# A change to a kernel

A Trainium2 kernel in raw Bass for eight cores. Each change is traced through the code before it is run; then its result is given, and at the end why.

## The inputs

From the reference program:

~~~python
kernel_name = 'mk_vit_tower_postln_d1_tok_img256_r4_b70ae5'
~~~

The reference program's inputs, by name, type and shape, before any split over the cores:

~~~text
x: float32 [128, 64, 64, 3]
L0_tok_fc0_w: float32 [3, 32]
L0_tok_fc0_b: float32 [32]
L0_tok_sw0: float32 [32, 32, 20, 20]
L0_tok_cw0: float32 [32, 32]
L0_tok_cb0: float32 [32]
L0_tok_sw1: float32 [32, 32, 20, 20]
L0_tok_cw1: float32 [32, 32]
L0_tok_cb1: float32 [32]
L0_tok_sw2: float32 [32, 32, 20, 20]
L0_tok_cw2: float32 [32, 32]
L0_tok_cb2: float32 [32]
L0_tok_sw3: float32 [32, 32, 20, 20]
L0_tok_cw3: float32 [32, 32]
L0_tok_cb3: float32 [32]
L0_tok_fc1_w: float32 [32, 64]
L0_tok_fc1_b: float32 [64]
L0_tok_fc2_w: float32 [64, 1]
L0_tok_fc2_b: float32 [1]
L0_attn_Wk: float32 [64, 64]
L0_attn_Wv: float32 [64, 64]
L0_attn_Wr: float32 [64, 64]
L0_attn_Wo: float32 [64, 64]
L0_attn_Wk_ffn: float32 [64, 256]
L0_attn_Wv_ffn: float32 [256, 64]
L0_attn_Wr_ffn: float32 [64, 64]
L0_attn_g1: float32 [64]
L0_attn_b1: float32 [64]
L0_attn_g2: float32 [64]
L0_attn_b2: float32 [64]
L0_attn_spatial_decay: float32 [64]
L0_attn_spatial_first: float32 [64]
L0_ffn_W1: float32 [64, 256]
L0_ffn_b1: float32 [256]
L0_ffn_Wg: float32 [256, 8]
L0_ffn_bg: float32 [8]
L0_ffn_Wd: float32 [8, 256, 64]
L0_ffn_bd: float32 [8, 64]
~~~

## The kernel

This version passes the check below. Parts that the changes do not touch are left out, as marked.

~~~python
from contextlib import ExitStack
import numpy as np
import concourse.bass as bass
from concourse import mybir
F32 = mybir.dt.float32
ALU = mybir.AluOpType
ACT = mybir.ActivationFunctionType
AX = mybir.AxisListType
B, HW, CH, MODES, LAYERS = 128, 64, 32, 20, 4
G = 16
CORES = B // G
PAIRS, QUADS = G // 2, G // 4
J = 4
OCTS = PAIRS // J
OCT = 2 * HW * HW
KR = 2 * MODES
HID, E = 256, 8
T64, CT = HW, HW
TOK, TILES = G * HW // 2, G * HW // 128
TAIL_W = (("ident", 128), ("wk", 128), ("wv", 128), ("wr", 128), ("wo", 128), ("wr_f", 128), ("wk_f", 2 * HID), ("w1", 2 * HID),
          ("wv_f", 2 * CT), ("wg", 2 * E), ("wd", 2 * E * CT), ("b1m", 2), ("bd", TOK), ("bg", TILES * E), ("rank", TILES * E),
          ("g1", 1), ("b1", 1), ("g2", 1), ("b2", 1), ("decay", 1), ("first", 1), ("eps", 1))
TAIL_WORDS = sum(words for name, words in TAIL_W)
NEG = -1e38
FC2_COLS = 15 + 32
FC = 128 + FC2_COLS
W_MODES = list(range(0, MODES, 2)) + list(range(1, MODES, 2))
def dft_tables():
    k, n = np.arange(MODES), np.arange(HW)
    ang = 2 * np.pi * np.outer(n, k) / HW
    cos, sin = np.cos(ang) / 8, np.sin(ang) / 8
    over_w = np.zeros((J, HW // 2, 2, 2, MODES // 2, 2, 2))
    over_h = np.zeros((2, HW, 4 * KR))
    h6 = over_h.reshape(2, HW, 2, 2, MODES, 2)
    back_h = np.zeros((128, 2, HW))
    rows = back_h[:2 * KR].reshape(2, 4, 2, 5, 2, HW)
    back_w = np.zeros((128, 2, HW))
    twice = np.where(k == 0, 1.0, 2.0)[:, None]
    for i in range(2):
        h6[i, :, 0, 0, :, i], h6[i, :, 0, 1, :, i] = cos, -sin
        h6[i, :, 1, 0, :, i], h6[i, :, 1, 1, :, i] = sin, cos
        rows[0, :, i, :, i], rows[1, :, i, :, i] = cos.T.reshape(4, 5, HW), -sin.T.reshape(4, 5, HW)
        back_w[64 * i:64 * i + MODES, i], back_w[64 * i + 32:64 * i + 32 + MODES, i] = (twice * cos.T)[W_MODES], (-twice * sin.T)[W_MODES]
    for i in range(J):
        for odd in range(2):
            over_w[i, :, odd, 0, :, i // 2, i % 2], over_w[i, :, odd, 1, :, i // 2, i % 2] = cos[:32, odd::2], -sin[:32, odd::2]
    real = back_h.reshape(128, 128)
    imag = np.zeros((128, 128))
    imag[:KR], imag[KR:2 * KR] = -real[KR:2 * KR], real[:KR]
    return {"t_over_w": over_w.reshape(128, J * KR), "t_over_h": over_h.reshape(128, 4 * KR),
            "t_back_h": np.concatenate([real, imag], axis=1),
            "t_back_w": back_w.reshape(128, 128),
            "t_quads": np.repeat(np.eye(4), CH, axis=0)}
def build(nc, t, out):
    with ExitStack() as ctx:
        def sem(name):
            return ctx.enter_context(nc.semaphore(name))
        MODE_WORDS = CH // 2 * KR * G + 2 * 5 * MODES * CH
        fc0_w = ctx.enter_context(nc.sbuf_tensor("fc0_parts", [128, 256], F32))[:, :]
        WORDS = 53208 - 256 - MODE_WORDS
        arena = ctx.enter_context(nc.sbuf_tensor("arena", [128, WORDS], F32))
        with nc.sbuf_tensor("modes", [128, MODE_WORDS], F32) as modes:
            pass
        parts = ctx.enter_context(nc.sbuf_tensor("parts", [128, MODE_WORDS], F32))
        ps = ctx.enter_context(nc.psum_tensor("ps", [128, 8, 512], F32))
        top = [0]
        def take(n):
            top[0] += n
            assert top[0] <= WORDS, top
            return arena[:, top[0] - n:top[0]]
        over_w, over_h, back_h, back_w = take(J * KR), take(4 * KR), take(256), take(128)
        cwb = take(129)
        cw, cb = cwb[:, 0:128], cwb[:, 128:129]
        biases = take(3)
        fc0_b, fc1_b, fc2_b = (biases[:, i:i + 1] for i in range(3))
        x = take(OCTS * OCT)
        TW = 4096
        T = [take(TW), take(TW)]
        F2 = T[0]
        gel = [T[0][:, 1024 * i:1024 * i + 1024] for i in range(4)]
        Xt = take(3 * 1280 + 256)
        Z = arena[:, top[0] - 8192:top[0]]
        xin = [Z[:, 4096 * o:4096 * o + 4096] for o in range(OCTS)]
        VR = 128
        VROWS = 2 * MODES * CH + 32
        Y = modes[:, 0:CH // 2 * KR * G]
        V = [Y[:, VROWS * qd:VROWS * qd + VROWS] for qd in range(QUADS)]
        SW = 5 * 8 * CH
        stage = take(SW)
        stage_last = Y[:, 6656:6656 + SW]
        SF = 5 * MODES * CH
        S = modes[:, MODE_WORDS - 2 * SF:MODE_WORDS - SF]
        W = [take(8 * 128) for a in range(5)] + [Y[:, a * 1024:(a + 1) * 1024] for a in range(5)]
        W_ALL = arena[:, top[0] - 5 * 1024:top[0]]
        fc0_raw, fc_raw = modes[:, MODE_WORDS - 256:MODE_WORDS], S[:, 0:FC]
        ht = S[:, 512:1024]
        fc2_w = fc_raw[:, 128:FC]
        fc1_w = fc_raw[:, 0:128]
        x0_parts = [parts[:, i:i + 512] for i in (8192, 8704, 9216, 9728, 7168, 7680)]
        halves = [modes[:, MODE_WORDS - 2 * SF + 1024 * i:MODE_WORDS - 2 * SF + 1024 * i + 1024] for i in range(6)]
        quads = take(4)
        idle = W[0][:, 0:512]
        zero = take(1)
        X0_PARTS = (0, 1, 2, 3, 4, 5, 6, 7, 14, 15)
        X_PIECES = [(0, 1024 * i, 1024 * i + 1024) for i in range(4)] + [(1, 0, 2048), (1, 2048, 3072), (1, 3072, 4096)]
        NCONST = 4
        consts, biases_loaded, quads_loaded, layer_w = (sem(n) for n in ("consts", "biases_loaded", "quads_loaded", "layer_w"))
        gated = sem("gated")
        xin_loaded = [sem(f"xin_loaded{i}") for i in range(len(X_PIECES))]
        fc0_loaded, fc0_cut, fc0_split, fc0_ps, x_dve = (sem(n) for n in ("fc0_loaded", "fc0_cut", "fc0_split", "fc0_ps", "x_dve"))
        xin_zeroed, idle_ready, xch_sb, xch_dve, xcl_sb, xcl_pool = (
            sem(n) for n in ("xin_zeroed", "idle_ready", "xch_sb", "xch_dve", "xcl_sb", "xcl_pool"))
        x_ready = sem("x_ready")
        halves_sb, halves_dve, t_sb, y_ps, y_sb = (sem(n) for n in ("halves_sb", "halves_dve", "t_sb", "y_ps", "y_sb"))
        f2_ps, f2_sb, xt_sb = sem("f2_ps"), sem("f2_sb"), sem("xt_sb")
        staged, w_spread, a_spread = [sem(f"staged{i}") for i in range(3)], sem("w_spread"), sem("a_spread")
        mix_ps, s_sb = sem("mix_ps"), sem("s_sb")
        v_loaded = [sem(f"v_loaded{i}") for i in range(QUADS)]
        z_ps, z_dve, z_act, o_ps = sem("z_ps"), sem("z_dve"), sem("z_act"), sem("o_ps")
        fc_loaded = sem("fc_loaded")
        fc1_ps, g_sb, fc2_ps, ht_sb = (sem(n) for n in ("fc1_ps", "g_sb", "fc2_ps", "ht_sb"))
        tp_ps = sem("tp_ps")
        tail_loaded, stored, dve_step, var_in, std_in = (sem(n) for n in ("tail_loaded", "stored", "dve_step", "var_in", "std_in"))
        ln_in, hT_sb, kvr_ps, y_in, wo_ps = sem("ln_in"), sem("hT_sb"), sem("kvr_ps"), sem("y_in"), sem("wo_ps")
        kf_ps, r2_ps, relu_sb, kk_sb, vf_ps = sem("kf_ps"), sem("r2_ps"), sem("relu_sb"), sem("kk_sb"), sem("vf_ps")
        w1_ps, hid_sb, hid_lo_sb, wd_split, lg_ps = (sem(n) for n in ("w1_ps", "hid_sb", "hid_lo_sb", "wd_split", "lg_ps"))
        prod_sb, ex_ps, gates_in, gT_ps, gT_sb = sem("prod_sb"), sem("ex_ps"), sem("gates_in"), sem("gT_ps"), sem("gT_sb")
        bd_ps, bd_sb, v_in, sig_sb, scan_in = sem("bd_ps"), sem("bd_sb"), sem("v_in"), sem("sig_sb"), sem("scan_in")
        top_in, past_in, p_in, exp_sb, logits_in = sem("top_in"), sem("past_in"), sem("p_in"), sem("exp_sb"), sem("logits_in")
        centred, summed, prod_act = sem("centred"), sem("summed"), sem("prod_act")
        pool_y, x1_in, hx_in, out_ready = sem("pool_y"), sem("x1_in"), sem("hx_in"), sem("out_ready")
        block = ctx.enter_context(nc.Block())
        def bank(i):
            return ps[:, i, :]
        Y_RING, F2_RING, S_RING, Z_RING = (2, 3, 6, 7), (4, 5, 1, 7), (0, 2, 3, 6), (2, 3, 1, 0)
        OUT_PAIRS = (4, 6)
        HID_RING, EX_RING, TP_BANKS = (0, 1, 2, 4), (3, 5, 6), ((0, 7), (6, 0), (6, 0))
        WARM_FIRST = 4
        WARM = (3, 1, 11, 3, 1, 4, 1, 1)
        FC1_PAIRS, FC2_BANK = (0, 4, 6), 2
        def fc_block(n):
            return G * (n % 2) + n // 2
        def fc_x(n):
            return x[own(n), 512 * fc_block(n // 2):512 * fc_block(n // 2) + 512]
        def own(n):
            return slice(64 * (n % 2), 64 * (n % 2) + 64)
        def r(ap):
            return ap.bitcast(mybir.dt.float32r)
        def bank8(i):
            return ps[:, i, :].rearrange("p (h w) -> p h w", h=8)
        def x_piece(c):
            o, c0 = divmod(512 * c, 4096)
            return [i for i, (a, b0, b1) in enumerate(X_PIECES) if a == o and b0 <= c0 < b1][0]
        def load_x(eng, pieces):
            for i in pieces:
                o, c0, c1 = X_PIECES[i]
                if o == 0 or c0 >= 512 * (X0_PARTS[8] - 8):
                    src = t["x"][o, :, c0:c1].rearrange("(o p) f -> o p f", o=1)
                    eng.dma_start(xin[o][:, c0:c1], src.to_broadcast([4, 32, c1 - c0])).then_inc(xin_loaded[i], 16)
                else:
                    eng.wait_ge(xin_zeroed, i - 3)
                    eng.dma_start(xin[1][0:32, c0:c1], t["x"][1, :, c0:c1]).then_inc(xin_loaded[i], 16)
        def xcols(c, i):
            o, k = divmod(c, 8)
            return x[:, o * OCT:(o + 1) * OCT].rearrange("p (h i w) -> p i h w", h=HW, i=2)[:, i, 8 * k:8 * k + 8, :]
        ACT_SPREADS = {7: 4, 12: 6}
        POOL_SPREADS = {n: i + 1 for i, n in enumerate(n for n in range(15) if n not in ACT_SPREADS)}
# ... lines 168 to 170 left out
        def x0_part(c):
            return x0_parts[c % 4 if c < 8 else 4 + X0_PARTS.index(c) - 8]
        def fc0_bank(p, i):
            return ((2 * p + 2) % 8 if p < FC0_FIRST else (0, 4)[p % 2]) + i
        def x0_done(p):
            return 3 * (p + 1) // 2 if p % 2 else 3 * p // 2 + 2
        def fc0_products(c):
            return 2 * FC0_ORDER.index(c) + 2
        def x_rows(l, u, hh):
            if l:
                return (l - 1) * 32 + 24 + 16 * (u // 2) + 8 * (hh + 1)
            b = 8 * (u // 2) + 4 * hh
            return x0_done(max(FC0_ORDER.index(c) for c in range(b, b + 4)))
        def half_sums(eng, ops, l, q, done):
            e, u, hh, odd = l * 16 + q, q // 4, q // 2 % 2, q % 2
            if e >= 6:
                eng.wait_ge(t_sb, e - 5)
            eng.wait_ge(x_ready, x_rows(l, u, hh))
            src = x[:, u // 2 * OCT:(u // 2 + 1) * OCT].rearrange(
                "p (h i v w) -> p i v h w", h=HW, i=2, v=2)[:, u % 2, :, 32 * hh:32 * hh + 32, :]
            ops.tensor_tensor(halves[e % 6].rearrange("p (h w) -> p h w", w=32), src[:, 0], src[:, 1],
                              ALU.subtract if odd else ALU.add).then_inc(done, 1)
        def spread(n, by_act=False):
            tt, a = divmod(n, 5)
            Q = 4 if tt < 2 else 2
            dst = W[n % 10].rearrange("p (m q f) -> p m q f", m=8, q=4)[:, :, 0:Q]
            src = (stage, stage, stage_last)[tt][:, a * 256:(a + 1) * 256].rearrange("p (m o f) -> p m o f", m=8, o=1)
            if by_act:
                for q in range(Q):
                    nc.scalar.activation(dst[:, :, q], src[:, :, 0], ACT.Identity,
                                         scale=quads[:, q:q + 1]).then_inc(a_spread, 1)
                return
            own = quads[:, 0:Q].rearrange("p (o q u) -> p o q u", o=1, u=1)
            nc.gpsimd.tensor_tensor(dst, src.to_broadcast([128, 8, Q, CH]), own.to_broadcast([128, 8, Q, CH]),
                                    ALU.mult).then_inc(w_spread, 1)
        def s_part(s, tt, a):
            return s[:, a * 640:a * 640 + 640].rearrange("p (o y) -> p o y", o=CH)[:, :, 8 * tt:min(8 * tt + 8, MODES)]
        def z_step(n):
            qd, k = divmod(n, 8)
            dst = Z[0:VR, :].rearrange("p (h r o) -> p h r o", h=HW, r=J)[:, :, qd % 2::2]
            return dst[:, :, :, 4 * k:4 * k + 4], bank(Z_RING[n % 4])[0:VR, :].rearrange("p (o r h) -> p h r o", o=4, r=2)
        def load_v(eng, qd, i):
            for kr in range(2):
                p0 = 8 * kr + 4 * (qd // 2) + 2 * i + qd % 2
                src = S[p0:p0 + 113:16, :].rearrange("p (a f) -> p a f", a=5)
                c0 = i * MODES * CH
                eng.dma_start(V[qd][KR * kr:KR * kr + KR, c0:c0 + MODES * CH], src).then_inc(v_loaded[qd], 16)
        tail_w = W_ALL[:, 0:TAIL_WORDS]
        c0, cut = 0, {}
        for name, words in TAIL_W:
            cut[name] = tail_w[:, c0:c0 + words]
            c0 += words
        bufs = [x[:, TOK * i:TOK * i + TOK] for i in range(2 * G)]
        (dev, hT, decay_t, v_sb, r_sb, top_now, carry_e, new_e, past_e, now_e,
# ... lines 225 to 228 left out
        PROD, POOL_SUMS = (E + 1) * CT, TILES - 2
        ACT_PRODUCTS = (3, 6)
# ... lines 231 to 236 left out
        gT = Z[:, PROD * TILES + 640:PROD * TILES + 768]
        def starts(ap):
            return ap.rearrange("p (q t) -> p q t", t=T64)[:, :, 0:1]
        def by_row(ap):
            return ap.rearrange("p (m h) -> p h m", h=4)
        def by_tile(ap):
            return ap.rearrange("p (h m) -> p h m", h=4)
        def part(ap, h):
            return ap[:, 128 * h:128 * h + 128]
        def products(n):
            acts = len([m for m in ACT_PRODUCTS if m <= n])
            return (prod_act, acts) if n in ACT_PRODUCTS else (prod_sb, n + 1 - acts)
        def gated_tile(n):
            return 2 * (n % 4) + n // 4
        def tail_tensor(pe):
            mm = nc.tensor.matmul
            def keep_warm(n):
                for _ in range(n):
                    mm(bank(3), cut["ident"], cut["wd"][:, 0:TOK], start=True, stop=True)
            def turn(i, src):
                for h in range(4):
                    pe.wait_ge(ln_in, 2 * i + h // 2 + 1)
                    ins = nc.tensor.transpose(part(bank(TP_BANKS[i][h // 2]), h % 2), part(src, h), cut["ident"])
                    if h % 2:
                        ins.then_inc(tp_ps, 1)
            def hidden(w, filled):
                for i in range(2):
                    for m in range(2):
                        c = HID * i + 128 * m
                        mm(bank(HID_RING[2 * i + m]), cut[w][:, c:c + 128], hT, start=True, stop=True).then_inc(filled, 1)
            pe.wait_ge(tail_loaded, 16)
            keep_warm(WARM[0])
# ... lines 269 to 271 left out
            for b, w in ((1, "wk"), (2, "wv"), (4, "wr")):
                mm(bank(b), cut[w], hT, start=True, stop=True).then_inc(kvr_ps, 1)
            keep_warm(WARM[2])
            pe.wait_ge(y_in, 1)
            for h in range(4):
                mm(part(bank(5), h), by_row(past_p)[:, h], cut["wo"], start=True, stop=True).then_inc(wo_ps, 1)
            keep_warm(WARM[3])
            turn(1, dev)
# ... lines 280 to 282 left out
            for h in range(4):
                mm(part(bank(7), h), part(hT, h), cut["wr_f"], start=True, stop=True).then_inc(r2_ps, 1)
            for i in range(2):
                pe.wait_ge(kk_sb, 2 * i + 2)
# ... lines 287 to 308 left out
            for n in range(TILES):
# ... lines 310 to 321 left out
                if n == 1:
# ... lines 323 to 325 left out
                    pe.wait_ge(gT_sb, 1)
                    mm(bank(1), gT[0:64, :], cut["bd"][0:64, :], start=False, stop=True).then_inc(bd_ps, 1)
        def tail_scalar(act):
            tables = [0]
            def table(f):
                nc.scalar.activation(spare[:, tables[0]:tables[0] + 1], cut["eps"], f)
                tables[0] += 1
            def norm(i):
                act.wait_ge(var_in, i + 1)
                nc.scalar.activation(rstd, mv.rearrange("p (k s) -> p k s", s=2)[:, :, 1], ACT.Sqrt,
                                     bias=cut["eps"]).then_inc(std_in, 1)
            def turned(i, dst, gain=1.0, bias=0.0):
                for k in range(2):
                    act.wait_ge(tp_ps, 2 * i + k + 1)
                    src = bank(TP_BANKS[i][k])[:, 0:256].rearrange("p (h m) -> p h m", h=2)
                    nc.scalar.activation(dst[:, 2 * k:2 * k + 2], src, ACT.Identity, scale=gain, bias=bias).then_inc(hT_sb, 1)
            act.wait_ge(tail_loaded, 16)
            table(ACT.Sqrt)
# ... lines 344 to 348 left out
            for i, ap in enumerate((carry_e, new_e, now_e)):
                act.wait_ge(scan_in, i + 1)
                nc.scalar.activation(ap, ap, ACT.Exp).then_inc(exp_sb, 1)
            act.wait_ge(past_in, 1)
            nc.scalar.activation(past_e, past_e, ACT.Exp).then_inc(exp_sb, 1)
# ... lines 354 to 368 left out
            for f in range(4):
                act.wait_ge(w1_ps, f + 1)
                nc.scalar.activation(hid[:, TOK * f:TOK * f + TOK], bank(HID_RING[f]), ACT.Gelu,
                                     bias=cut["b1m"][:, f % 2:f % 2 + 1]).then_inc(hid_sb, 1)
            table(ACT.Exp)
            act.wait_ge(logits_in, 1)
# ... lines 375 to 417 left out
        def tail_vector(dve):
            steps, norms = [0], [0]
            def step(ins):
                steps[0] += 1
                ins.then_inc(dve_step, 1)
                dve.wait_ge(dve_step, steps[0])
            tt, stt = nc.vector.tensor_tensor, nc.vector.scalar_tensor_tensor
            reduce = nc.vector.tensor_reduce
            def tile(ap, k):
                return ap[:, CT * k:CT * k + CT]
            def moments(src, k):
                return nc.vector.bn_stats(bn[:, 6 * k:6 * k + 6], tile(src, k))
            def aggregate(k):
                return nc.vector.bn_aggr(mv[:, 2 * k:2 * k + 2], bn[:, 6 * k:6 * k + 6])
            def tiles(ap):
                return ap.rearrange("p (k c) -> p k c", c=CT)
            def normalise(src, dst, done):
                norms[0] += 1
                dve.wait_ge(var_in, norms[0])
                means = mv.rearrange("p (k s) -> p k s", s=2)[:, :, 0:1]
                tt(tiles(dst), tiles(src), means.to_broadcast([128, TILES, CT]), ALU.subtract).then_inc(centred, 1)
                dve.wait_ge(std_in, norms[0])
                step(nc.vector.reciprocal(rstd, rstd))
                dve.wait_ge(centred, norms[0])
                for i in range(2):
                    half, k = dst[:, TOK // 2 * i:TOK // 2 * (i + 1)], slice(TILES // 2 * i, TILES // 2 * (i + 1))
                    scale = rstd[:, k].rearrange("p (k o) -> p k o", o=1).to_broadcast([128, TILES // 2, CT])
                    tt(tiles(half), tiles(half), scale, ALU.mult).then_inc(done, 1)
            def layer_norm(src, dst, done):
                for k in range(TILES):
                    ins = moments(src, k)
                step(ins)
                for k in range(TILES):
                    ins = aggregate(k)
                ins.then_inc(var_in, 1)
                normalise(src, dst, done)
# ... lines 454 to 501 left out
            for f in range(4):
# ... lines 503 to 505 left out
                tt(r(hid_lo[:, c]), hid[:, c], hid_hi[:, c], ALU.subtract).then_inc(hid_lo_sb, 1)
            def te(ap):
                return ap.rearrange("p (k e) -> p k e", e=E)
            def over_e(ap):
                return ap.rearrange("p (k o) -> p k o", o=1).to_broadcast([128, TILES, E])
            dve.wait_ge(lg_ps, 1)
# ... lines 512 to 523 left out
            def product(n):
                k = gated_tile(n)
                dve.wait_ge(ex_ps, n + 1)
                tt(prod[k][:, CT:PROD].rearrange("p (e c) -> p e c", e=E), bank(EX_RING[n % 3]).rearrange("p (e c) -> p e c", e=E),
                   gate[:, E * k:E * k + E].rearrange("p (e o) -> p e o", o=1).to_broadcast([128, E, CT]),
                   ALU.mult).then_inc(prod_sb, 1)
            def expert_sum(n):
                k = gated_tile(n)
                dve.wait_ge(bd_sb, 1)
                if n < POOL_SUMS:
                    dve.wait_ge(summed, n + 1)
                else:
                    dve.wait_ge(*products(n))
                m = 1 + (E // 2 if n < POOL_SUMS else E)
                step(reduce(tile(moe, k), prod[k][:, 0:CT * m].rearrange("p (e c) -> p c e", e=m), AX.X, ALU.add))
                step(moments(moe, k))
                return aggregate(k)
# ... lines 541 to 552 left out
        def _(pool):
# ... lines 554 to 569 left out
            def fold(l, quarters):
                for q in quarters:
                    half_sums(pool, nc.gpsimd, l, q, halves_sb)
# ... lines 573 to 577 left out
            for l in range(LAYERS):
# ... lines 579 to 586 left out
                if l + 1 < LAYERS:
                    pool.wait_ge(staged[0], l * 16 + 32)
                    for n in range(5):
                        spread(n)
                    for qd in range(QUADS):
                        pool.wait_ge(v_loaded[qd], 64 * (l + 1))
                    fold(l + 1, range(16))
            tail_gpsimd(pool)
        @block.sync
        def _(sp):
            load_x(sp, range(1))
            sp.dma_start(fc0_raw, t["fc0_w"]).then_inc(fc0_loaded, 16)
            load_x(sp, range(1, 7))
            for dst, name in ((over_w, "t_over_w"), (over_h, "t_over_h"),
                              (back_h, "t_back_h"), (back_w, "t_back_w")):
                sp.dma_start(dst, t[name]).then_inc(consts, 16)
            sp.dma_start(stage, t["sw"][0, 0:128]).then_inc(staged[0], 16)
            sp.wait_ge(w_spread, 5)
            sp.dma_start(stage, t["sw"][0, 128:256]).then_inc(staged[1], 16)
            for l in range(LAYERS):
                sp.wait_ge(x_ready, l * 32 + 24)
                sp.dma_start(cwb, t["cwb"][l]).then_inc(layer_w, 16)
                sp.wait_ge(f2_ps, l * 12 + 12)
                sp.dma_start(stage_last[0:64, :], t["sw"][l, 256:320]).then_inc(staged[2], 16)
                sp.wait_ge(s_sb, l * 15 + 15)
                load_v(sp, 0, 0)
                for qd in range(1, QUADS):
                    for i in range(2):
                        load_v(sp, qd, i)
                sp.wait_ge(w_spread, l * 13 + 13)
                if l + 1 < LAYERS:
# ... lines 618 to 622 left out
            sp.dma_start(tail_w, t["tail_w"]).then_inc(tail_loaded, 16)
            for qd in range(QUADS):
                sp.wait_ge(v_loaded[qd], 64 * LAYERS)
            sp.dma_start(fc_raw, t["fc_w"]).then_inc(fc_loaded, 16)
            for i in range(2):
                c = slice(TOK // 2 * i, TOK // 2 * (i + 1))
                sp.wait_ge(out_ready, i + 1)
                sp.dma_start(out[:, c], res[:, c]).then_inc(stored, 16)
            sp.wait_ge(stored, 32)
        @block.tensor
        def _(pe):
            mm = nc.tensor.matmul
            pe.wait_ge(idle_ready, 1)
            for n in range(WARM_FIRST):
                mm(bank(1), idle[:, 0:128], idle, start=True, stop=True)
            pe.wait_ge(fc0_split, 2)
            def fc0(p):
                c = FC0_ORDER[p]
                if p >= 4:
                    pe.wait_ge(x_ready, x0_done(p - (4 if p < FC0_FIRST else 2)))
                if c < 8:
                    pe.wait_ge(xcl_sb, c + 1)
# ... lines 645 to 648 left out
                for i in range(2):
                    w = slice(128 * i, 128 * i + 128)
                    lhsT, rhs = ((r(fc0_w[:, w]), r(x0_part(c))) if c in X0_PARTS else
                                 (fc0_raw[:, w], xin[1][:, 512 * (c - 8):512 * (c - 8) + 512]))
                    mm(bank(fc0_bank(p, i)), lhsT, rhs, start=True, stop=True).then_inc(fc0_ps, 1)
            for p in range(FC0_FIRST):
                fc0(p)
            for l in range(LAYERS):
                pe.wait_ge(consts, 16 * NCONST)
                for u in range(4):
                    pe.wait_ge(t_sb, l * 16 + 4 * (u + 1))
                    for k in range(8):
                        n = 8 * u + k
                        if n in (0, 2):
                            pe.wait_ge(x_ready, (l * 32 + (24 if n else 21)) if l else x0_done(10 if n else 12))
                        if n >= 4:
                            pe.wait_ge(y_sb, l * 32 + n - 3)
                        for c in range(2):
                            o = bank(Y_RING[n % 4])[:, 160 * c:160 * c + 160].rearrange("p (x v m) -> p x v m", x=2, v=2)
                            for odd in range(2):
                                for p in range(0, 128, 64):
                                    c0 = odd * 2048 + (2 * k + c) * 128
                                    m = mm(o[p:p + 64, :, odd], T[u % 2][:, c0 + p // 64:c0 + 128:2], over_w[:, 80 * odd:80 * odd + 80],
                                           start=True, stop=True)
                        m.then_inc(y_ps, 1)
                        if l == 0 and n < 8 * OCTS - FC0_FIRST:
                            fc0(FC0_FIRST + n)
                for n in range(12):
                    tt, k = divmod(n, 4)
                    M = 128 if tt < 2 else 64
                    if tt == 0:
# ... lines 680 to 682 left out
                    for c in range(4):
                        for ri in range(2):
                            for p in range(0, M, 64):
                                c0 = ((4 * k + c) * 2 + ri) * MODES * G + tt * 128 + p
                                m = mm(bank(F2_RING[n % 4])[p:p + 64, 2 * KR * c:2 * KR * c + 2 * KR], Y[:, c0:c0 + 64],
                                       over_h[:, 2 * KR * ri:2 * KR * ri + 2 * KR], start=ri == 0, stop=ri == 1)
                    m.then_inc(f2_ps, 1)
                for n in range(15):
                    tt, a = divmod(n, 5)
                    P = 128 if tt < 2 else 64
                    pe.wait_ge(xt_sb, l * 3 + tt + 1)
                    if n in ACT_SPREADS:
                        pe.wait_ge(a_spread, l * 6 + ACT_SPREADS[n])
                    else:
                        pe.wait_ge(w_spread, l * 13 + POOL_SPREADS[n])
                    if n >= 4:
                        pe.wait_ge(s_sb, l * 15 + n - 3)
                    for b in range(4):
                        for k2 in range(2):
                            c0 = tt * 1280 + (5 * b + a) * 64
                            lhsT = Xt[0:P, c0 + 32 * k2:c0 + 32 * k2 + 32]
                            o = bank(S_RING[n % 4])[32 * b:32 * b + 32, 0:2 * P].rearrange("p (q k o) -> p q k o", k=2, o=CH)
                            c1 = (2 * b + k2) * 128
                            m = mm(o[:, :, k2], lhsT, W[n % 10][0:P, c1:c1 + P], start=True, stop=True)
                    m.then_inc(mix_ps, 1)
                def back_over_h(qd, steps=range(8)):
                    pe.wait_ge(v_loaded[qd], 64 * (l + 1))
                    for k in steps:
                        n = 8 * qd + k
                        if n >= 4:
                            pe.wait_ge(z_act if n % 2 else z_dve, l * 16 + n // 2 - 1)
                        for c in range(4):
                            for part in range(4):
                                i, rr = divmod(part, 2)
                                c0 = i * MODES * CH + (4 * k + c) * MODES
                                m = mm(bank(Z_RING[n % 4])[32 * part:32 * part + 32, 128 * c:128 * c + 128],
                                       V[qd][:, c0:c0 + 32], back_h[:, 128 * rr:128 * rr + 128], start=True, stop=True)
                        m.then_inc(z_ps, 1)
                def channels(n):
                    for i in range(2):
                        mm(bank8(OUT_PAIRS[n % 2] + i), cw, xcols(n, i), start=True, stop=False)
                def finish(o):
                    pe.wait_ge(z_dve, l * 16 + 8 * (o + 1))
                    pe.wait_ge(z_act, l * 16 + 8 * (o + 1))
                    for k in range(8):
                        n = 8 * o + k
                        if k >= 2:
                            pe.wait_ge(x_ready, l * 32 + 24 + 2 * n - 2)
                            channels(n)
                        for h in range(8):
                            z0 = (8 * k + h) * 128
                            for i in range(2):
                                q = slice(64 * i, 64 * i + 64)
                                m = mm(bank(OUT_PAIRS[n % 2] + i)[:, 64 * h:64 * h + 64], Z[q, z0:z0 + 128],
                                       back_w[q, q], start=False, stop=h == 7)
                        m.then_inc(o_ps, 2)
                pe.wait_ge(layer_w, l * 16 + 16)
                channels(0)
                pe.wait_ge(s_sb, l * 15 + 15)
                channels(1)
                back_over_h(0)
                back_over_h(1)
                back_over_h(2, range(4))
                finish(0)
                pe.wait_ge(x_ready, l * 32 + 24 + 14)
                channels(8)
                back_over_h(2, range(4, 8))
                back_over_h(3)
                pe.wait_ge(x_ready, l * 32 + 24 + 16)
                channels(9)
                finish(1)
            def fc2(n):
                v, half = divmod(n, 2)
                q, b = 2 * half + v % 2, v // 2
                pe.wait_ge(g_sb, v + 1)
                ins = mm(bank(FC2_BANK)[32 * q:32 * q + 32, :], fc2_w[:, 15 - b:47 - b], gel[v % 4][:, 512 * half:512 * half + 512],
                         start=b == 0, stop=b == G - 1)
                if half:
                    ins.then_inc(fc2_ps, 1)
            pe.wait_ge(fc_loaded, 16)
            for v in range(2 * G):
                if v < 3:
                    pe.wait_ge(x_ready, (148, 150, 152)[v])
                else:
                    pe.wait_ge(g_sb, v - 2)
                for half in range(2):
                    ins = mm(bank(FC1_PAIRS[v % 3] + half), fc1_w[own(half)], fc_x(2 * v + half), start=True, stop=True)
                ins.then_inc(fc1_ps, 1)
                if v % 2 and v >= 3:
                    for m in range(2 * v - 6, 2 * v - 2):
                        fc2(m)
            for n in range(4 * G - 4, 4 * G):
                fc2(n)
            tail_tensor(pe)
        @block.scalar
        def _(act):
            act.wait_ge(biases_loaded, 16)
            def x0(p):
                for i in range(2):
                    if i and p in DVE_X0.values():
                        continue
                    if p - 1 in DVE_X0.values():
                        act.wait_ge(x_dve, list(DVE_X0.values()).index(p - 1) + 1)
                    act.wait_ge(fc0_ps, 2 * p + i + 1)
                    ins = nc.scalar.activation(xcols(FC0_ORDER[p], i), bank8(fc0_bank(p, i)), ACT.Identity, bias=fc0_b)
                    if i == 0 or p % 2:
                        ins.then_inc(x_ready, 1)
            for p in range(FC0_FIRST):
                x0(p)
            for l in range(LAYERS):
                act.wait_ge(consts, 16 * NCONST)
                if l:
                    act.wait_ge(w_spread, l * 13)
                for n in range(32):
                    u, k = divmod(n, 8)
                    act.wait_ge(y_ps, l * 32 + n + 1)
                    dst = Y[:, k * 1280:(k + 1) * 1280].rearrange("p (k i w) -> p k i w", i=2, w=8)
                    src = bank(Y_RING[n % 4])[:, 0:320].rearrange("p (k i w) -> p k i w", i=2, w=2)
                    nc.scalar.activation(dst[:, :, :, 2 * u:2 * u + 2], src, ACT.Identity).then_inc(y_sb, 1)
                    if l == 0 and n < 8 * OCTS - FC0_FIRST:
                        x0(FC0_FIRST + n)
                act.wait_ge(quads_loaded, 16)
                act.wait_ge(staged[1], l * 16 + 16)
                act.wait_ge(f2_ps, l * 12 + 10)
                spread(7, by_act=True)
                act.wait_ge(staged[2], l * 16 + 16)
                act.wait_ge(mix_ps, l * 15 + 3)
                spread(12, by_act=True)
                act.wait_ge(s_sb, l * 15 + 15)
                load_v(act, 0, 1)
                act.wait_ge(layer_w, l * 16 + 16)
                for n in range(16):
                    if n % 8 == 0:
                        for m in range(2 * n + 1, 2 * n + 16, 2):
                            act.wait_ge(z_ps, l * 32 + m + 1)
                            dst, src = z_step(m)
                            nc.scalar.activation(dst, src, ACT.Identity).then_inc(z_act, 1)
                    act.wait_ge(o_ps, l * 32 + 2 * n + 2)
                    b = OUT_PAIRS[n % 2]
                    dst = x[:, 1024 * n:1024 * n + 1024].rearrange("p (h i w) -> p h i w", i=2, w=HW)
                    src = ps[:, b:b + 2, :].rearrange("p i (h w) -> p h i w", w=HW)
                    nc.scalar.activation(dst, src, ACT.Gelu, bias=cb).then_inc(x_ready, 2)
            for v in range(2 * G):
                act.wait_ge(fc1_ps, v + 1)
                if v >= 4:
                    act.wait_ge(fc2_ps, v - 3)
                pair = ps[:, FC1_PAIRS[v % 3]:FC1_PAIRS[v % 3] + 2, :].rearrange("p b f -> p (b f)")
                nc.scalar.activation(gel[v % 4], pair, ACT.Gelu, bias=fc1_b).then_inc(g_sb, 1)
            tail_scalar(act)
        @block.vector
        def _(dve):
            nc.vector.memset(idle, 0.0).then_inc(idle_ready, 1)
            for o, c0, c1 in X_PIECES[4:6]:
                nc.vector.memset(xin[o][:, c0:c1], 0.0).then_inc(xin_zeroed, 1)
            dve.wait_ge(fc0_loaded, 16)
            nc.vector.tensor_copy(r(fc0_w), fc0_raw).then_inc(fc0_cut, 1)
            dve.wait_ge(fc0_cut, 1)
            for q in (1, 3):
                p = slice(32 * q, 32 * q + 32)
                nc.vector.tensor_tensor(r(fc0_w[p]), fc0_raw[p], fc0_w[p], ALU.subtract).then_inc(fc0_split, 1)
            def turn(l, u, quarter):
                e = l * 16 + 4 * u + quarter
                hh, odd = divmod(quarter, 2)
                if l == 0 and odd:
                    dve.wait_ge(halves_dve, e // 2 + 1)
                else:
                    dve.wait_ge(halves_sb, e - 7 if l else e // 2 + 1)
                src = halves[e % 6].rearrange("p (h w) -> p h w", w=32)
                dst = T[u % 2][:, 2048 * odd:2048 * odd + 2048].rearrange(
                    "p (c h e) -> p h c e", h=HW, e=2)[:, 32 * hh:32 * hh + 32]
                nc.vector.transpose(dst, src).then_inc(t_sb, 1)
            def fold_and_turn(u, hh):
                half_sums(dve, nc.vector, 0, 4 * u + 2 * hh + 1, halves_dve)
                turn(0, u, 2 * hh)
                turn(0, u, 2 * hh + 1)
            def x0(p):
                dve.wait_ge(biases_loaded, 16)
                dve.wait_ge(fc0_ps, 2 * p + 2)
                nc.vector.tensor_scalar(xcols(FC0_ORDER[p], 1), bank8(fc0_bank(p, 1)), fc0_b, None, ALU.add).then_inc(x_dve, 1)
            for c in range(8):
                if c in DVE_HIGH:
# ... lines 864 to 877 left out
            for l in range(LAYERS):
                for u in range(1, 4):
                    if u == 1 and l:
                        dve.wait_ge(x_ready, l * 32 + 24)
                    if u >= 2:
                        dve.wait_ge(y_ps, l * 32 + 8 * (u - 1))
# ... lines 884 to 889 left out
                for n in range(12):
                    tt, k = divmod(n, 4)
                    M = 128 if tt < 2 else 64
                    if n == 8:
                        dve.wait_ge(xt_sb, l * 3 + 1)
                    dve.wait_ge(f2_ps, l * 12 + n + 1)
                    c0 = tt % 2 * 1280
                    dst = F2[0:M, c0:c0 + 1280].rearrange("p (k g c) -> p k g c", g=CH // 2, c=2)
                    src = bank(F2_RING[n % 4])[0:M, 0:8 * KR].rearrange("p (g k c) -> p k g c", g=4, c=2)
                    nc.vector.tensor_copy(dst[:, :, 4 * k:4 * k + 4], src).then_inc(f2_sb, 1)
                    if k == 3:
                        dve.wait_ge(f2_sb, l * 12 + n + 1)
                        dst = Xt[0:M, tt * 1280:(tt + 1) * 1280].rearrange("p (x k r i) -> p r x k i",
                                                                           x=MODES, k=4, r=2)
                        for ri in range(2):
                            m = nc.vector.transpose(dst[:, ri], F2[0:M, c0 + 640 * ri:c0 + 640 * ri + 640])
                        m.then_inc(xt_sb, 1)
                dve.wait_ge(xt_sb, l * 3 + 3)
                for n in range(15):
                    tt, a = divmod(n, 5)
                    w = 256 if tt < 2 else 128
                    dve.wait_ge(mix_ps, l * 15 + n + 1)
                    src = bank(S_RING[n % 4])[:, 0:w].rearrange("p (y o) -> p o y", o=CH)
                    nc.vector.tensor_copy(s_part(S, tt, a), src).then_inc(s_sb, 1)
                dve.wait_ge(w_spread, l * 13 + 13)
                dve.wait_ge(a_spread, l * 6 + 6)
                for n in range(32):
                    if n % 2 == 0:
                        if n == 16:
                            dve.wait_ge(o_ps, l * 32 + 16)
                        dve.wait_ge(z_ps, l * 32 + n + 1)
                        dst, src = z_step(n)
                        nc.vector.tensor_copy(dst, src).then_inc(z_dve, 1)
                if l + 1 < LAYERS:
                    for quarter in range(4):
# ... lines 925 to 929 left out
def twice(a):
    n = a.shape[1]
    d = np.zeros((128, 2 * n), a.dtype)
    d[:64, :n], d[64:, n:] = a, a
    return d
def tail_weights(a):
    A, F = "L0_attn_", "L0_ffn_"
    halves = lambda w: w.reshape(2, 128, -1).transpose(1, 0, 2).reshape(128, -1)
    column = lambda v: np.tile(v, 2).reshape(128, 1)
    bd = np.zeros((128, TOK), a[F + "bd"].dtype)
    for k in range(TILES):
        bd[E * k:E * k + E, CT * k:CT * k + CT] = a[F + "bd"]
    w = {"ident": np.eye(128, dtype=np.float32), "wk": twice(a[A + "Wk"]), "wv": twice(a[A + "Wv"]), "wr": twice(a[A + "Wr"]),
# ... lines 943 to 945 left out
         "bg": np.tile(a[F + "bg"], (128, TILES)),
         "rank": np.tile(np.arange(E, 0, -1).astype(np.float32), (128, TILES)),
# ... lines 948 to 950 left out
    return np.concatenate([w[name] for name, words in TAIL_W], axis=1)
def laid_out(inputs):
# ... lines 953 to 957 left out
    F = a["x"].dtype
    d["fc0_w"] = np.zeros((128, 256), F)
    for q, i, j in np.ndindex(4, 2, J):
        row, col = 32 * q + 12 * i + 3 * j, 128 * i + CH * j
# ... lines 962 to 974 left out
    d["fc_b"] = np.stack([np.tile(a["L0_tok_fc0_b"], 4), np.tile(a["L0_tok_fc1_b"], 2),
# ... lines 976 to 981 left out
def kernel(**inputs):
    import concourse.bacc as bacc
    from concourse.bass_utils import run_bass_kernel_spmd
    nc = bacc.Bacc("TRN2", target_bir_lowering=False, num_devices=1)
    in_maps = laid_out(inputs)
    t = {k: nc.dram_tensor(k, v.shape, F32, kind="ExternalInput").ap() for k, v in in_maps[0].items()}
    out = nc.dram_tensor("out", (128, TOK), F32, kind="ExternalOutput").ap()
    build(nc, t, out)
    r = run_bass_kernel_spmd(nc, in_maps, core_ids=list(range(CORES)))
    h = np.stack([r.results[c]["out"] for c in range(CORES)])
    return h.reshape(CORES, 2, OCTS, 2, 16, 4, 2, CT).transpose(0, 2, 1, 3, 6, 4, 5, 7).reshape(B, HW, CT)
~~~

## The check

Each version is built for the chip and then run in the instruction-level simulator with its race detector on. The run must end, and the outputs must be finite and agree with the reference within bounds. A version can fail by a data race, a semaphore race, a deadlock, NaN or inf, wrong values, a read of memory that it has not written, or a refusal by the build. The simulator fills memory that was never written with NaN and refuses most reads of bytes that still belong to an earlier tile.

## Change 1, to the kernel above

~~~diff
--- before.py
+++ after.py
@@ -47,8 +47,9 @@
     real = back_h.reshape(128, 128)
     imag = np.zeros((128, 128))
     imag[:KR], imag[KR:2 * KR] = -real[KR:2 * KR], real[:KR]
+    crossed = lambda a: np.concatenate([a[:, HW:], a[:, :HW]], axis=1)
     return {"t_over_w": over_w.reshape(128, J * KR), "t_over_h": over_h.reshape(128, 4 * KR),
-            "t_back_h": np.concatenate([real, imag], axis=1),
+            "t_back_h": np.concatenate([real, imag, crossed(real), crossed(imag)], axis=1),
             "t_back_w": back_w.reshape(128, 128),
             "t_quads": np.repeat(np.eye(4), CH, axis=0)}
 def build(nc, t, out):
@@ -68,7 +69,7 @@
             top[0] += n
             assert top[0] <= WORDS, top
             return arena[:, top[0] - n:top[0]]
-        over_w, over_h, back_h, back_w = take(J * KR), take(4 * KR), take(256), take(128)
+        over_w, over_h, back_h, back_w = take(J * KR), take(4 * KR), take(512), take(128)
         cwb = take(129)
         cw, cb = cwb[:, 0:128], cwb[:, 128:129]
         biases = take(3)
@@ -713,14 +714,15 @@
                             pe.wait_ge(z_act if n % 2 else z_dve, l * 16 + n // 2 - 1)
                         for c in range(4):
                             for part in range(4):
-                                i, rr = divmod(part, 2)
-                                c0 = i * MODES * CH + (4 * k + c) * MODES
+                                c0 = part // 2 * MODES * CH + (4 * k + c) * MODES
                                 m = mm(bank(Z_RING[n % 4])[32 * part:32 * part + 32, 128 * c:128 * c + 128],
-                                       V[qd][:, c0:c0 + 32], back_h[:, 128 * rr:128 * rr + 128], start=True, stop=True)
+                                       V[qd][:, c0:c0 + 32], back_h[:, 128 * part:128 * part + 128], start=True, stop=True)
                         m.then_inc(z_ps, 1)
                 def channels(n):
                     for i in range(2):
-                        mm(bank8(OUT_PAIRS[n % 2] + i), cw, xcols(n, i), start=True, stop=False)
+                        for a in range(2):
+                            rows, cols = (slice(64 * b, 64 * b + 64) for b in (a, a ^ i))
+                            mm(bank8(OUT_PAIRS[n % 2] + i)[cols], cw[rows, rows], xcols(n, i)[rows], start=True, stop=False)
                 def finish(o):
                     pe.wait_ge(z_dve, l * 16 + 8 * (o + 1))
                     pe.wait_ge(z_act, l * 16 + 8 * (o + 1))
~~~

### Trace

1. The diff in order.
 - `dft_tables`: `t_back_h` grows from [128,256] to [128,512]. It becomes real, imag, crossed(real), crossed(imag), where `crossed` swaps the two 64-column halves.
 - `build`: `back_h` becomes `take(512)`, so every later arena offset moves by 256 words.
 - `back_over_h`: the moving operand becomes `back_h[:, 128*part:...]`. The `V` slices and the Z_RING banks (2,3,1,0) stay.
 - `channels(n)`: two K=128, M=128 matmuls become four with K=64, M=64, into banks 4/5 or 6/7. No semaphore changes.

2. Space. MODE_WORDS = 16·40·16 + 6400 = 16640, so WORDS = 53208−256−16640 = 36312. The takes are 160+160+512+128+129+3 = 1092, then x 16384 (17476), T 8192 (25668), Xt 4096 (29764), stage 1280 (31044), W 5120 (36164), quads 4 and zero 1, giving 36169. That is 143 words (572 bytes) below the limit. The allocations still take 53208 words = 212832 bytes, `parts` reusing the bytes of the released `modes`, under the about 208 KiB that the Trainium skill's SBUF page calls usable. Whether the left-out lines 168-170 take arena words cannot be seen. `Z` and `W_ALL` derive from `top`, so they follow the shift, which is a multiple of 1024 bytes; the V views derive from `modes`, which does not move.

3. Who writes the new 256 words? `sp.dma_start(dst, t[name]).then_inc(consts, 16)` copies the whole 512-word `back_h`. PE waits `consts >= 16*NCONST` = 64, all four table loads, so no partial count can satisfy it. DRAM shapes come from `v.shape`. `laid_out` is partly left out, so its copy of the tables is not visible.

4. Does `128*part` pick the right table? Before, part 0,1,2,3 used real, imag, real, imag. Now part 0 uses real, 1 imag, 2 crossed(real), 3 crossed(imag). `part // 2 * MODES * CH` equals the old i offset. The last slice is 384:512, in bounds. Rows 80-127 of the crossed tables are zero just like the old ones, because only columns move. The K=128 products keep the same V operands.

5. What does crossing swap? `real` has columns (slot, h). `z_step` reads `(o r h)` and writes Z at J index `qd % 2 + 2*r`. `finish` uses `Z[q, z0:z0+128]` as the stationary operand, so output partition is 32·J + channel. Slot is thus J//2, the 64-partition half. For i=1 the spectral output of half 0 now lands on partitions 64-127 of bank OUT+1, and the reverse.

6. Does `channels` match? With i=0, a=0: rows 0-63 to cols 0-63; a=1: 64-127 to 64-127. With i=1, a=0: rows 0-63 to 64-127; a=1: rows 64-127 to 0-63. So the i=1 images cross in both terms, and the sums join like with like. The tuple `(a, a ^ i)` is evaluated at once. This requires `cw` to be block-diagonal with equal blocks, and `cb` equal in both halves. The packing of `cwb` is left out, but four images sharing one channel matrix need that form.

7. Are later layers still right? ScalarE writes x with i=1 crossed after layer 0. In layer 1 the transform carries J//2 from the x partition: `over_w` columns end in (i//2, i%2), and Y puts them at 8·(J//2)+2u+J%2. `load_v` and the (4,2,5) row split bring J//2 back as slot. Mode weights do not depend on the image, so the crossed images pass through, and both terms cross back. Parity: crossed after layer 0, straight after 1, crossed after 2, straight after 3. `LAYERS` is 4, so `fc1` and the tail see the old layout.

8. Operand legality. `cw[rows, rows]` and `xcols(n,i)[rows]` start together at 0 or 64; output starts at 0 or 64. The moving operand is [64,8,64], the output the same, 512 fp32 in one bank. The row tile comes from the input start and the column tile from the output start, both allowed positions.

9. Could `start=True` erase a partner? In bank 4 the a=0 product clears only quadrants 0-1; a=1 clears 2-3. In bank 5 a=0 covers 2-3 and a=1 covers 0-1. By the skill's PSUM page the zero region is bank × quadrants written, so neither clears the other. All 512 columns of all four quadrants have bits set before `finish` adds with `start=False`.

10. Do row tiles collide? For n=0 the tiles are (0,0)→bank 4, (64,64)→bank 4, (0,64)→bank 5, (64,0)→bank 5. All four may overlap. In column half 0 the two row tiles write banks 4 and 5; in half 1, banks 4 and 5 as well. No two share a bank × quadrant, the measured collision condition. AWS's broader sentence bars different row tiles from one bank at the same time, and the pair in bank 4 comes under that wording, so a residue remains.

11. `finish` next: h=0, i=0 uses rows 0-63, all columns, bank 4. The earlier product from rows 64-127 wrote bank 4 quadrants 2-3. Is it still running? Between them stands the (0,64) product, occupying the same rows that `finish` needs. Matmuls end in program order, so the bank 4 product of rows 64-127 ends before that one. The i=1 `finish` product needs rows 64-127, held by (64,0), which ends after the bank 5 product of (0,64). At k≥2 the same sequence holds; before it stand products in the other pair. No semaphore separates these, only array occupancy.

12. Waits. `channels(0)` stays behind `layer_w`, `channels(1)` behind `s_sb` 15(l+1), and k≥2 behind `x_ready` l·32+24+2n−2, meaning Gelu n−2 has drained the pair. For n=15 in layer 3 that is 148, reached after Gelu 13. Increments sit on `finish`'s last matmul, and `channels` increments nothing, so counts are unchanged. ScalarE overwrites x tile n only after `o_ps` for n, behind all four reads.

13. Weighing. Space, tables, image parity and semaphores close. The riskiest new access is the pair of different row tiles in one bank, followed by `finish` from the opposite row tile. It is closed by `cols` putting concurrent writers in separate quadrants, and likely by the array occupancy of step 11. A strict row-tile bank check is the remaining way to fail, as a conflict. The forecast is a pass.

Verdict before the run: it passes the check (chance of passing: 77 in 100).

### Result

The version passed the check. It also gave the right result on a Trainium2 chip.

## Why change 1 passed

A near version failed with a data race:

~~~text
PsumBankConflict: PSUM bank conflict (core 0): PE WRITE(ps) and the earlier PE WRITE(ps) both use PSUM bank 5, partitions 0-31, and nothing orders them: the earlier instruction is PE instruction #576 and engine PE is only synchronized with PE instructions through #540. PSUM collision: two Tensor Engine matmuls from different row tiles (stationary operands at SBUF partitions 64 and 0, tiling mode 64x64) write the same PSUM bank quadrant (partitions 0-63 and 0-63) without ordering. The PE array runs different row tiles of one tiling mode concurrently; on trn2 this is NRT error 1004 (PSUM_COLLISION) at 4 or more fp32 columns per matmul and silently wrong sums at 1-2 columns.
[cut]
~~~

From that version to this one (the hunks that bear on the fault; 2 others are left out):

~~~diff
--- before.py
+++ after.py
@@ -135,5 +135,5 @@
             return ps[:, i, :]
         Y_RING, F2_RING, S_RING, Z_RING = (2, 3, 6, 7), (4, 5, 1, 7), (0, 2, 3, 6), (2, 3, 1, 0)
-        OUT_RING = (4, 5, 6, 7)
+        OUT_PAIRS = (4, 6)
         HID_RING, EX_RING, TP_BANKS = (0, 1, 2, 4), (3, 5, 6), ((0, 7), (6, 0), (6, 0))
         WARM_FIRST = 4
@@ -720,29 +720,27 @@
                         m.then_inc(z_ps, 1)
                 def channels(n):
-                    for step in range(2):
-                        for i in range(2):
-                            for a in range(2):
-                                m = n + (a + step) % 2
-                                rows, cols = slice(64 * a, 64 * a + 64), slice(64 * (a ^ i), 64 * (a ^ i) + 64)
-                                src, dst = (ap.rearrange("p (h i w) -> p i h w", i=2, w=HW)[:, i] for ap in (
-                                    x[rows, 512 * m:512 * m + 512], bank(OUT_RING[m % 4])[cols, :]))
-                                mm(dst, cw[rows, rows], src, start=step == 0, stop=False)
+                    for i in range(2):
+                        for a in range(2):
+                            rows, cols = (slice(64 * b, 64 * b + 64) for b in (a, a ^ i))
+                            mm(bank8(OUT_PAIRS[n % 2] + i)[cols], cw[rows, rows], xcols(n, i)[rows], start=True, stop=False)
                 def finish(o):
                     pe.wait_ge(z_dve, l * 16 + 8 * (o + 1))
                     pe.wait_ge(z_act, l * 16 + 8 * (o + 1))
-                    for k in range(16):
-                        n = 16 * o + k
-                        if k >= 4 and k % 2 == 0:
-                            pe.wait_ge(x_ready, l * 32 + 24 + n - 2)
+                    for k in range(8):
+                        n = 8 * o + k
+                        if k >= 2:
+                            pe.wait_ge(x_ready, l * 32 + 24 + 2 * n - 2)
                             channels(n)
-                        for h in range(4):
-                            z0 = (4 * k + h) * 128
-                            m = mm(bank(OUT_RING[n % 4])[:, 128 * h:128 * h + 128], Z[0:VR, z0:z0 + 128],
-                                   back_w[0:VR, :], start=False, stop=h == 3)
-                        m.then_inc(o_ps, 1)
+                        for h in range(8):
+                            z0 = (8 * k + h) * 128
+                            for i in range(2):
+                                q = slice(64 * i, 64 * i + 64)
+                                m = mm(bank(OUT_PAIRS[n % 2] + i)[:, 64 * h:64 * h + 64], Z[q, z0:z0 + 128],
+                                       back_w[q, q], start=False, stop=h == 7)
+                        m.then_inc(o_ps, 2)
                 pe.wait_ge(layer_w, l * 16 + 16)
                 channels(0)
                 pe.wait_ge(s_sb, l * 15 + 15)
-                channels(2)
+                channels(1)
                 back_over_h(0)
                 back_over_h(1)
~~~

The place most likely to break is `channels(n)`. It now issues 64x64 products from stationary rows 0 and 64, and TensorE can run different row tiles at once. The rule comes from the message, and the PSUM skill page agrees: two row tiles of one tiling mode must not write one bank × quadrant unordered.

What keeps it right is `mm(bank8(OUT_PAIRS[n % 2] + i)[cols], cw[rows, rows], xcols(n, i)[rows], start=True, stop=False)`, with `cols` taken from `a ^ i`. In bank 4 (n even) rows 0-63 write partitions 0-63 and rows 64-127 write 64-127. In bank 5 the two cross. Among the `channels` products each bank half therefore has one row tile. `finish` does not keep that pairing: from stationary partitions q it writes all 128 partitions of bank i of the pair. Those are products of 64 rows by 128 columns, not the 64x64 tiles that the message names. The values still add up like with like, because `back_h[:, 128 * part:128 * part + 128]` delivers i=1 already crossed.

The near version looped `for step in range(2)` with `m = n + (a + step) % 2`. For n=0, i=0, bank 1 of its ring, 5, takes rows 64 into partitions 64-127 at step 0 and rows 0 into partitions 0-63 at step 1. With i=1, bank 5 takes rows 64 into partitions 0-63, at step 0. So rows 64 and rows 0 both write bank 5, partitions 0-63, as the message reports. The two products are issued one right after the other with no wait between them, and write different columns (i=1 and i=0) of the same quadrants. They are the only two of that call into this bank half.

The trace in hindsight. The forecast was right. Steps 9 and 10 decided it, by giving each row tile its own half of each bank. Step 11 is right that the first `finish` product uses all array columns: the stationary operand `Z[q, z0:z0+128]` has 128 columns, so this product writes all 128 partitions of bank 4, including 64-127, which the rows-64 product of `channels` wrote. Step 11 closed that by array occupancy: the (0,64) product between them is on the same rows. The pass agrees with that but does not prove it; the message speaks only of row tiles of one tiling mode, and this product is not a 64x64 one. Its sentence "No semaphore separates these, only array occupancy" is false for n = 0, 1 and 8: `back_over_h` products are issued after those `channels` calls, and `finish` first waits on `z_dve` and `z_act` counts that only those products can bring about. For k≥2 it is true that no semaphore separates them. Step 2's total rested on left-out lines 168-170, step 3's copy of the tables on `laid_out`, and step 6's block-diagonal `cw` on packing not printed; the pass settles all three. The residue in step 10, AWS's broader bank wording, did no harm in the chip run.

To carry over. When a full-array matmul is split into row tiles, list bank, output partitions and stationary start partition for each product, and check that no two row tiles of one tiling mode write the same bank quadrant unordered, even in different columns of it.
